# A change to a kernel

A Trainium2 kernel in Tile. Each change is traced through the code before it is run; then its result is given, and at the end why.

## The kernel

This version passes the check below.

~~~python
from contextlib import ExitStack
import concourse.bass as bass
import concourse.tile as tile
from concourse import mybir
from concourse.bass import ts
from concourse.masks import make_identity
from concourse._compat import with_exitstack
F32 = mybir.dt.float32
I32 = mybir.dt.int32
U32 = mybir.dt.uint32
AF = mybir.ActivationFunctionType
ALU = mybir.AluOpType
AX = mybir.AxisListType
P = 128
KW = 4
EPS = 1e-5
FMAX = 3.4028234663852886e38
@with_exitstack
def gated_xattn_moe(
    ctx: ExitStack,
    tc: tile.TileContext,
    x: bass.AP,
    kvT: bass.AP,
    seg: bass.AP,
    g_xattn: bass.AP,
    g_ffn: bass.AP,
    wq: bass.AP,
    wkv: bass.AP,
    wo: bass.AP,
    gw: bass.AP,
    w1: bass.AP,
    b1: bass.AP,
    w2: bass.AP,
    b2: bass.AP,
    out: bass.AP,
    B: int,
    LKV: int,
):
    nc = tc.nc
    NTOK, D = x.shape
    E = b2.shape[0]
    F = b1.shape[1] * P
    NT = NTOK // P
    KD = D // P
    NF = F // P
    H, HD = 16, 16
    TPB = NT // B
    GMAX = 2
    sizes = [2, 2, 1, 1, 1, 1] + [2] * ((NT - 8) // 2)
    GROUPS = [(sum(sizes[:i]), n) for i, n in enumerate(sizes)]
    EDGE = KW - 1
    LKW = LKV + 2 * EDGE
    TOPK = 2
    CAP = NTOK + P
    ROW = D + 2 * E
    NS = (NTOK * TOPK + E * (P - 1)) // P
    PE, SP = mybir.EngineType.PE, mybir.EngineType.SP
    SYNC = mybir.DependencyInfo(mybir.DependencyClass.Sync, mybir.DependencyReason.DATA)
    ORDER = mybir.DependencyInfo(mybir.DependencyClass.NoSync, mybir.DependencyReason.DATA)
    def surely(tiles):
        return max(0, -((E * (P - 1) - TOPK * P * tiles) // P))
    NW = NS - surely(GROUPS[-1][0])
    const = ctx.enter_context(tc.tile_pool(name="const", bufs=1))
    dram = ctx.enter_context(tc.tile_pool(name="dram", bufs=1, space=bass.MemoryType.DRAM))
    near = [dram.tile([P + EDGE, 2 * D], F32, name=f"near{b}") for b in range(B)]
    every = dram.tile([B * LKW, 2 * D], F32, name="every")
    xs = dram.tile([E * CAP + P, ROW], F32, name="xs")
    xv = x.rearrange("(b p j) d -> b p j d", p=P, j=TPB)
    ov = out[0:NTOK].rearrange("(b p j) d -> b p j d", p=P, j=TPB)
    seg_i = const.tile([P, NT], I32, name="seg_i")
    nc.sync.dma_start(out=seg_i, in_=seg)
    src0 = const.tile([P, KD, P], F32, name="src0")
    nc.sync.dma_start(out=src0, in_=kvT[:, :, EDGE : EDGE + P])
    wkv_sb = const.tile([P, KD, 2 * D], F32, name="wkv_sb")
    nc.scalar.dma_start(out=wkv_sb, in_=wkv)
    wq_sb = const.tile([P, KD, D], F32, name="wq_sb")
    wo_sb = const.tile([P, KD, D], F32, name="wo_sb")
    gates = const.tile([P, 2], F32, name="gates")
    nc.scalar.dma_start(out=wq_sb, in_=wq)
    nc.scalar.dma_start(out=gates[:, 0:1], in_=g_xattn.partition_broadcast(P))
    nc.scalar.dma_start(out=gates[:, 1:2], in_=g_ffn.partition_broadcast(P))
    x_sb = const.tile([P, NT, D], F32, name="x_sb")
    for b in range(B):
        nc.sync.dma_start(out=x_sb[:, ts(b, TPB), :], in_=xv[b])
    src_rest = const.tile([P, KD, B - 1, P], F32, name="src_rest")
    for b in range(1, B):
        nc.sync.dma_start(
            out=src_rest[:, :, b - 1, :], in_=kvT[:, :, b * LKW + EDGE : b * LKW + EDGE + P]
        )
    gw_sb = const.tile([P, KD, E], F32, name="gw_sb")
    w2_sb = const.tile([P, E * NF, D], F32, name="w2_sb")
    nc.scalar.dma_start(out=wo_sb, in_=wo)
    nc.scalar.dma_start(out=gw_sb, in_=gw)
    ident = const.tile([P, P], F32, name="ident")
    make_identity(nc, ident)
    all_one = const.tile([P, P], F32, name="all_one")
    nc.vector.memset(all_one, 1.0)
    upto = const.tile([P, P], F32, name="upto")
    nc.gpsimd.affine_select(
        out=upto,
        in_=all_one,
        pattern=[[1, P]],
        compare_op=ALU.is_gt,
        fill=0.0,
        base=0,
        channel_multiplier=-1,
    )
    lowere = const.tile([P, E, E], F32, name="lowere")
    nc.gpsimd.memset(lowere, 0.0)
    for e in range(E):
        nc.gpsimd.memset(lowere[:, e, 0 : e + 1], 1.0)
    def iota_f(name, shape, pattern, base=0, cm=0):
        t_i = const.tile(shape, I32, name=name + "_i")
        nc.gpsimd.iota(t_i, pattern=pattern, base=base, channel_multiplier=cm)
        t_f = const.tile(shape, F32, name=name)
        nc.gpsimd.tensor_copy(t_f, t_i)
        return t_f
    NJ = NTOK // P
    eid = iota_f("eid", [P, E], [[1, E]])
    ebase = iota_f("ebase", [P, E], [[CAP, E]])
    pbase = iota_f("pbase", [P, E], [[CAP, E]], cm=1)
    jfull = iota_f("jfull", [P, NJ], [[P, NJ]], base=P)
    jany = iota_f("jany", [P, NJ], [[P, NJ]], base=1)
    sid = iota_f("sid", [P, NS], [[1, NS]])
    srow = iota_f("srow", [P, NS], [[P, NS]])
    tokid = const.tile([P, NT + 1], I32, name="tokid")
    nc.gpsimd.iota(
        tokid[:, 0:NT].rearrange("p (b j) -> p b j", j=TPB),
        pattern=[[P * TPB, B], [1, TPB]],
        base=0,
        channel_multiplier=TPB,
    )
    nc.gpsimd.iota(tokid[:, NT : NT + 1], pattern=[[0, 1]], base=NTOK, channel_multiplier=1)
    padrow = const.tile([P, ROW], F32, name="padrow")
    nc.gpsimd.memset(padrow, 0.0)
    nc.gpsimd.tensor_copy(
        padrow[:, D:ROW].rearrange("p (e c) -> p e c", c=2)[:, :, 1].bitcast(I32),
        tokid[:, NT : NT + 1].to_broadcast([P, E]),
    )
    seg_f = const.tile([P, NT], F32, name="seg_f")
    nc.vector.tensor_copy(seg_f, seg_i)
    neg = const.tile([P, NT, KW], F32, name="neg")
    for o in range(KW):
        nc.vector.tensor_scalar(
            neg[:, :, KW - 1 - o], seg_f, float(o), -FMAX, ALU.is_lt, ALU.mult
        )
    win = const.tile([P, NT], F32, name="win")
    nc.vector.tensor_scalar(win, seg_f, 0.0, float(LKV - 1 + EDGE), ALU.max, ALU.min)
    top = const.tile([P, 1], F32, name="top")
    nc.vector.tensor_reduce(top, win, AX.X, ALU.max)
    idx_near = const.tile([P, NT], I32, name="idx_near")
    nc.vector.tensor_scalar(idx_near, win, float(P - 1), None, ALU.min)
    idx_every = const.tile([P, NT], I32, name="idx_every")
    for b in range(B):
        nc.vector.tensor_scalar(
            idx_every[:, ts(b, TPB)], win[:, ts(b, TPB)], float(b * LKW), None, ALU.add
        )
    def project(kv, psum, src, n, table, first, name, copy=nc.scalar.copy):
        pkv = psum.tile([P, 2 * D], F32, tag="m", name=f"pkv_{name}")
        for k in range(KD):
            nc.tensor.matmul(
                pkv[0:n], src[:, k, 0:n], wkv_sb[:, k, :], start=(k == 0), stop=(k == KD - 1)
            )
        copy(kv[0:n], pkv[0:n])
        nc.sync.dma_start(out=table[first : first + n, :], in_=kv[0:n])
    def project_near(kv, psum, src, b):
        copy = nc.vector.tensor_copy if b == 0 else nc.scalar.copy
        project(kv, psum, src, P, near[b], EDGE, f"near{b}", copy)
        return nc.sync.dma_start(
            out=near[b][0:EDGE, :].unsqueeze(0),
            in_=kv[0:1, :].unsqueeze(1).to_broadcast([1, EDGE, 2 * D]),
        ).ins
    def gather(out, table, rows, idx):
        nc.gpsimd.indirect_dma_start(
            out=out.rearrange("p o d -> p (o d)"),
            out_offset=None,
            in_=bass.AP(
                tensor=table.tensor,
                offset=table.offset,
                ap=[[2 * D, rows], [1, 2 * D]],
            ),
            in_offset=bass.IndirectOffsetOnAxis(ap=idx, axis=0),
        )
    def gather_near(out, t):
        gather(out, near[t // TPB], P + EDGE, idx_near[:, t : t + 1])
    def moments(mv, x, name):
        st = stat.tile([P, 6], F32, tag="st", name=f"st_{name}")
        nc.vector.bn_stats(st, x)
        nc.vector.bn_aggr(mv, st)
    def rsqrt(pool, mv, rs, nm, n, name):
        v = pool.tile([P, n], F32, tag=f"v{n}", name=f"v_{name}")
        t = pool.tile([P, n], F32, tag=f"nt{n}", name=f"nt_{name}")
        g = nc.vector
        g.tensor_scalar(v, mv[:, :, 1], EPS, None, ALU.add)
        g.tensor_scalar(
            rs.bitcast(I32), v.bitcast(I32), -0.5, float(0x5F3759DF), ALU.mult, ALU.add
        )
        for _ in range(3):
            g.scalar_tensor_tensor(t, rs, -0.5, v, ALU.mult, ALU.mult)
            g.tensor_tensor(t, t, rs, ALU.mult)
            g.scalar_tensor_tensor(rs, t, 1.5, rs, ALU.add, ALU.mult)
        return g.scalar_tensor_tensor(nm, mv[:, :, 0], -1.0, rs, ALU.mult, ALU.mult).ins
    mva = const.tile([P, NT, 2], F32, name="mva")
    rsa = const.tile([P, NT], F32, name="rsa")
    nma = const.tile([P, NT], F32, name="nma")
    def normalise_first(t0, t1):
        for t in range(t0, t1):
            moments(mva[:, t, :], x_sb[:, t, :], f"a{t}")
        tiles = slice(t0, t1)
        rsqrt(stat, mva[:, tiles, :], rsa[:, tiles], nma[:, tiles], t1 - t0, f"a{t0}")
    stat = ctx.enter_context(tc.tile_pool(name="stat", bufs=3))
    far = const.tile([1, 1], I32, name="far")
    with tc.tile_pool(
        name="ps_t", bufs=1, space=bass.MemoryType.PSUM
    ) as ps_t:
        ptop = ps_t.tile([1, P], F32, tag="ptop", name="ptop")
        nc.tensor.transpose(ptop, top, ident)
        far_f = const.tile([1, 1], F32, name="far_f")
        nc.vector.tensor_reduce(far_f, ptop, AX.X, ALU.max)
        nc.vector.tensor_copy(far, far_f)
    far_v = nc.values_load(
        far,
        min_val=0,
        max_val=LKV - 1 + EDGE,
        skip_runtime_bounds_check_because="clipped above",
    )
    def project_all():
        with tc.tile_pool(name="tab", bufs=2) as tab, tc.tile_pool(
            name="ps_t", bufs=2, space=bass.MemoryType.PSUM
        ) as ps_t:
            for b in range(B):
                for r in range(0, LKW, P):
                    n = min(P, LKW - r)
                    first = b * LKW + r
                    src = tab.tile([P, KD, P], F32, tag="src", name=f"src_{first}")
                    nc.sync.dma_start(out=src[:, :, 0:n], in_=kvT[:, :, first : first + n])
                    kv = tab.tile([P, 2 * D], F32, tag="kv", name=f"kv_{first}")
                    project(kv, ps_t, src, n, every, first, f"all{first}")
    def layers(is_near):
        with ExitStack() as inner:
            _layers(inner, is_near)
    def _layers(ctx, is_near):
        def pool(name, bufs, psum=False):
            space = {"space": bass.MemoryType.PSUM} if psum else {}
            return ctx.enter_context(tc.tile_pool(name=name, bufs=bufs, **space))
        keep = pool("keep", 1)
        gat = pool("gat", 3)
        att = pool("att", 2)
        small = pool("small", 3)
        gate = pool("gate", 2)
        ffn = pool("ffn", 3)
        ps_m = pool("ps_m", 3, True)
        ps_q = pool("ps_q", 1, True)
        ps_x = pool("ps_x", 1, True)
        ps_h = pool("ps_h", 2, True)
        ps_y = pool("ps_y", 1, True)
        tg = keep.tile([P, 2], F32, name="tg")
        run = keep.tile([P, NT + 1, E], F32, name="run")
        nc.vector.memset(run[:, 0, :], 0.0)
        scatters, reads = [], []
        def scatter(rows, where):
            i = nc.gpsimd.indirect_dma_start(
                out=xs,
                out_offset=bass.IndirectOffsetOnAxis(ap=where, axis=0),
                in_=rows,
                in_offset=None,
            ).ins
            for other in scatters + reads:
                tc.declare_no_dep(i, other, reason="rows of their own")
            scatters.append(i)
        def reads_rows(i, done):
            for other in scatters[:done]:
                tc.add_manual_dep(i, other.name, SYNC, reason="rows of any scatter so far")
            for other in scatters[done:]:
                tc.declare_no_dep(i, other, reason="rows of their own")
            reads.append(i)
        gathered, ops, seen, scaled, published = {}, {}, {}, {}, {}
        def rows_of(t):
            gt = gat.tile([P, KW, 2 * D], F32, tag="g", name=f"g_{t}")
            if is_near:
                gather_near(gt, t)
            else:
                gather(gt, every, B * LKW, idx_every[:, t : t + 1])
            gathered[t] = gt
        def normalise(dst, t, rs, nm):
            nc.scalar.activation(dst, x_sb[:, t, :], AF.Identity, bias=nm, scale=rs)
        def stage_in(t):
            xn = att.tile([P, D], F32, tag="xn", name=f"xn_{t}")
            normalise(xn, t, rsa[:, t : t + 1], nma[:, t : t + 1])
            px = ps_m.tile([P, KD, P], F32, tag="m", name=f"px_{t}")
            for k in range(KD):
                nc.tensor.transpose(px[:, k, :], xn[:, ts(k, P)], ident)
            xnT = att.tile([P, KD, P], F32, tag="xnT", name=f"xnT_{t}")
            nc.scalar.copy(xnT, px)
            ops[t] = xnT
        def stage_ask(t):
            xnT = ops.pop(t)
            pq = ps_q.tile([P, D], F32, tag="q", name=f"pq_{t}")
            for k in range(KD):
                nc.tensor.matmul(
                    pq, xnT[:, k, :], wq_sb[:, k, :], start=(k == 0), stop=(k == KD - 1)
                )
            ops[t] = pq
        def stage_attend(t):
            pq = ops.pop(t)
            gt = gathered.pop(t)
            prod = att.tile([P, KW, D], F32, tag="prod", name=f"prod_{t}")
            sc = small.tile([P, KW, H], F32, tag="sc", name=f"sc_{t}")
            seen[t] = nc.vector.tensor_tensor(
                prod, pq.unsqueeze(1).to_broadcast([P, KW, D]), gt[:, :, 0:D], ALU.mult
            ).ins
            if t + 1 < NT:
                stage_ask(t + 1)
            first_blocks = t in published and surely(t) <= HURRY
            if first_blocks:
                tc.add_manual_dep(seen[t], scaled[t].name, ORDER, reason="the gate first")
            nc.vector.tensor_reduce(
                sc.rearrange("p o h -> p (o h)"),
                prod.rearrange("p o (h d) -> p (o h) d", d=HD),
                AX.X,
                ALU.add,
            )
            nc.vector.tensor_tensor(
                sc, sc, neg[:, t, :].unsqueeze(2).to_broadcast([P, KW, H]), ALU.add
            )
            mx = small.tile([P, H], F32, tag="mx", name=f"mx_{t}")
            nc.vector.tensor_reduce(mx, sc.rearrange("p o h -> p h o"), AX.X, ALU.max)
            nc.vector.tensor_tensor(
                sc, sc, mx.unsqueeze(1).to_broadcast([P, KW, H]), ALU.subtract
            )
            ex = small.tile([P, KW, H], F32, tag="ex", name=f"ex_{t}")
            nc.scalar.activation(ex, sc, AF.Exp, scale=HD**-0.5)
            sm = small.tile([P, H], F32, tag="sm", name=f"sm_{t}")
            nc.vector.tensor_reduce(sm, ex.rearrange("p o h -> p h o"), AX.X, ALU.add)
            rc = small.tile([P, H], F32, tag="rc", name=f"rc_{t}")
            nc.vector.reciprocal(rc, sm)
            pr = small.tile([P, KW, H], F32, tag="pr", name=f"pr_{t}")
            nc.vector.tensor_tensor(
                pr, ex, rc.unsqueeze(1).to_broadcast([P, KW, H]), ALU.mult
            )
            v = att.tile([P, KW, D], F32, tag="prod", name=f"v_{t}")
            mult = nc.vector.tensor_tensor(
                v.rearrange("p o (h d) -> p o h d", d=HD),
                gt[:, :, D : 2 * D].rearrange("p o (h d) -> p o h d", d=HD),
                pr.unsqueeze(3).to_broadcast([P, KW, H, HD]),
                ALU.mult,
            ).ins
            if first_blocks:
                tc.add_manual_dep(mult, published[t].name, ORDER, reason="the queue first")
            nc.vector.tensor_add(v[:, 0:2, :], v[:, 0:2, :], v[:, 2:4, :])
            ao = att.tile([P, D], F32, tag="ao", name=f"ao_{t}")
            nc.vector.tensor_add(ao, v[:, 0, :], v[:, 1, :])
            ops[t] = ao
        def stage_out(t):
            ao = ops.pop(t)
            pa = ps_m.tile([P, KD, P], F32, tag="m", name=f"pa_{t}")
            for k in range(KD):
                nc.tensor.transpose(pa[:, k, :], ao[:, ts(k, P)], ident)
            aoT = att.tile([P, KD, P], F32, tag="aoT", name=f"aoT_{t}")
            nc.scalar.copy(aoT, pa)
            po = ps_m.tile([P, D], F32, tag="m", name=f"po_{t}")
            for k in range(KD):
                nc.tensor.matmul(
                    po, aoT[:, k, :], wo_sb[:, k, :], start=(k == 0), stop=(k == KD - 1)
                )
            nc.vector.scalar_tensor_tensor(
                x_sb[:, t, :], po, tg[:, 0:1], x_sb[:, t, :], ALU.mult, ALU.add
            )
        def stage_route(g):
            t0, GT = GROUPS[g]
            tiles = slice(t0, t0 + GT)
            b, j = divmod(t0, TPB)
            stores.append(
                nc.sync.dma_start(out=ov[b, :, j : j + GT, :], in_=x_sb[:, tiles, :]).ins
            )
            mv = stat.tile([P, GMAX, 2], F32, tag="mv", name=f"mv_{g}")[:, 0:GT, :]
            rs = stat.tile([P, GMAX], F32, tag="rs", name=f"rs_{g}")[:, 0:GT]
            nm = stat.tile([P, GMAX], F32, tag="nm", name=f"nm_{g}")[:, 0:GT]
            for j in range(GT):
                moments(mv[:, j, :], x_sb[:, t0 + j, :], f"b{t0 + j}")
            scaled[t0 + GT] = rsqrt(stat, mv, rs, nm, GT, f"b{g}")
            row = gate.tile([P, GMAX, ROW], F32, tag="rows", name=f"rows_{g}", bufs=3)[:, 0:GT]
            row_meta = row[:, :, D:ROW].rearrange("p t (e c) -> p t e c", c=2)
            nc.gpsimd.tensor_copy(
                row_meta[:, :, :, 1].bitcast(I32),
                tokid[:, tiles].unsqueeze(2).to_broadcast([P, GT, E]),
            )
            best = gate.tile([P, GMAX, E], F32, tag="best", name=f"best_{g}")[:, 0:GT]
            which = gate.tile([P, GMAX, E], U32, tag="which", name=f"which_{g}")[:, 0:GT]
            pl = ps_m.tile([P, GT, E], F32, tag="m", name=f"pl_{g}")
            for j in range(GT):
                t = t0 + j
                xn = row[:, j, 0:D]
                normalise(xn, t, rs[:, j : j + 1], nm[:, j : j + 1])
                px = ps_m.tile([P, KD, P], F32, tag="m", name=f"px2_{t}")
                for k in range(KD):
                    nc.tensor.transpose(px[:, k, :], xn[:, ts(k, P)], ident)
                xT = att.tile([P, KD, P], F32, tag="xT", name=f"xT_{t}")
                nc.scalar.copy(xT, px)
                for k in range(KD):
                    nc.tensor.matmul(
                        pl[:, j, :],
                        xT[:, k, :],
                        gw_sb[:, k, :],
                        start=(k == 0),
                        stop=(k == KD - 1),
                    )
            for j in range(GT):
                nc.vector.max(best[:, j, :], pl[:, j, :])
                nc.vector.max_index(which[:, j, :], best[:, j, :], pl[:, j, :])
            ex = gate.tile([P, GMAX, E], F32, tag="exg", name=f"exg_{g}")[:, 0:GT]
            nc.vector.tensor_tensor(
                ex, pl, best[:, :, 0:1].to_broadcast([P, GT, E]), ALU.subtract
            )
            hot = gate.tile([P, GMAX, TOPK, E], F32, tag="hot", name=f"hot_{g}")[:, 0:GT]
            nc.vector.tensor_tensor(
                hot,
                which[:, :, 0:TOPK].unsqueeze(3).to_broadcast([P, GT, TOPK, E]),
                eid.unsqueeze(1).unsqueeze(1).to_broadcast([P, GT, TOPK, E]),
                ALU.is_equal,
            )
            pick = gate.tile([P, GMAX, E], F32, tag="pick", name=f"pick_{g}")[:, 0:GT]
            nc.vector.tensor_add(pick, hot[:, :, 0, :], hot[:, :, 1, :])
            for j in range(GT):
                t = t0 + j
                nc.vector.tensor_add(run[:, t + 1, :], run[:, t, :], pick[:, j, :])
            pp = ps_m.tile([P, GT * E], F32, tag="m", name=f"pp_{g}")
            nc.tensor.matmul(
                pp, upto, pick.rearrange("p t e -> p (t e)"), start=True, stop=False
            )
            nc.tensor.matmul(
                pp,
                all_one,
                run[:, tiles, :].rearrange("p t e -> p (t e)"),
                start=False,
                stop=True,
            )
            place = gate.tile([P, GMAX, E], F32, tag="place", name=f"place_{g}")[:, 0:GT]
            nc.vector.tensor_tensor(
                place,
                pp.rearrange("p (t e) -> p t e", e=E),
                ebase.unsqueeze(1).to_broadcast([P, GT, E]),
                ALU.add,
            )
            nc.vector.tensor_tensor(
                hot, hot, place.unsqueeze(2).to_broadcast([P, GT, TOPK, E]), ALU.mult
            )
            pos = gate.tile([P, GMAX, TOPK], I32, tag="pos", name=f"pos_{g}")[:, 0:GT]
            with nc.allow_low_precision("row numbers"):
                nc.vector.tensor_reduce(pos, hot, AX.X, ALU.add)
            nc.scalar.activation(ex, ex, AF.Exp)
            gs = gate.tile([P, GMAX], F32, tag="gs", name=f"gs_{g}")[:, 0:GT]
            nc.vector.tensor_reduce(gs, ex, AX.X, ALU.add)
            nc.vector.reciprocal(gs, gs)
            nc.vector.scalar_tensor_tensor(
                row_meta[:, :, :, 0],
                ex,
                tg[:, 1:2],
                gs.unsqueeze(2).to_broadcast([P, GT, E]),
                ALU.mult,
                ALU.mult,
            )
            for j in range(GT):
                for c in range(TOPK):
                    scatter(row[:, j, :], pos[:, j, c : c + 1])
        ready = []
        done = []
        stores = []
        issued = keep.tile([P, E], F32, name="issued")
        nc.gpsimd.memset(issued, 0.0)
        nextrow = keep.tile([P, E], F32, name="nextrow")
        nc.gpsimd.tensor_copy(nextrow, ebase)
        past = keep.tile([P, NW, E + 2], F32, name="past")
        nc.gpsimd.memset(past[:, :, 0], 1.0)
        nc.gpsimd.tensor_copy(past[:, :, E + 1], srow[:, 0:NW])
        step = keep.tile([P, 2, E + 2], F32, name="step")
        nc.gpsimd.memset(step, 0.0)
        nc.gpsimd.memset(step[:, 0, 1:E], 1.0)
        nc.gpsimd.memset(step[:, 1, E + 1 : E + 2], 1.0)
        base = keep.tile([P, E + 2], F32, name="base")
        nc.gpsimd.memset(base, 0.0)
        nc.gpsimd.memset(base[:, E + 1 : E + 2], float(E * CAP))
        took = keep.tile([P, E + 1], F32, name="took")
        nc.gpsimd.memset(took, 0.0)
        def queue(tiles, w):
            last = tiles == NT
            J = min(w, NJ)
            pn = ps_m.tile([P, E], F32, tag="m", name=f"pn_{tiles}")
            nc.tensor.matmul(pn, all_one, run[:, tiles, :], start=True, stop=True)
            left = gate.tile([P, E], F32, tag="left", name=f"left_{tiles}")
            nc.vector.tensor_tensor(left, pn, issued, ALU.subtract)
            over = gate.tile([P, E, J], F32, tag="over", name=f"over_{tiles}")
            nc.vector.tensor_tensor(
                over,
                left.unsqueeze(2).to_broadcast([P, E, J]),
                (jany if last else jfull)[:, 0:J].unsqueeze(1).to_broadcast([P, E, J]),
                ALU.is_ge,
            )
            new = gate.tile([P, E], F32, tag="new", name=f"new_{tiles}")
            nc.vector.tensor_reduce(new, over, AX.X, ALU.add)
            upb = gate.tile([P, E, E], F32, tag="upb", name=f"upb_{tiles}")
            nc.vector.tensor_tensor(
                upb, lowere, new.unsqueeze(1).to_broadcast([P, E, E]), ALU.mult
            )
            ends = gate.tile([P, E], F32, tag="ends", name=f"ends_{tiles}")
            nc.vector.tensor_reduce(ends, upb, AX.X, ALU.add)
            nc.vector.tensor_tensor(
                past[:, 0:w, 1 : E + 1],
                ends.unsqueeze(1).to_broadcast([P, w, E]),
                sid[:, 0:w].unsqueeze(2).to_broadcast([P, w, E]),
                ALU.is_le,
            )
            first = gate.tile([P, E], F32, tag="first", name=f"first_{tiles}")
            nc.vector.tensor_tensor(first, ends, new, ALU.subtract)
            nc.vector.scalar_tensor_tensor(
                base[:, 1 : E + 1], first, -float(P), nextrow, ALU.mult, ALU.add
            )
            nc.vector.tensor_tensor(
                step[:, 1, 0 : E + 1], base[:, 1 : E + 2], base[:, 0 : E + 1], ALU.subtract
            )
            val = gate.tile([P, w, 2, E + 2], F32, tag="val", name=f"val_{tiles}")
            nc.vector.tensor_tensor(
                val,
                past[:, 0:w, :].unsqueeze(2).to_broadcast([P, w, 2, E + 2]),
                step.unsqueeze(1).to_broadcast([P, w, 2, E + 2]),
                ALU.mult,
            )
            blk = gate.tile([P, w, 2], I32, tag="blk", name=f"blk_{tiles}", bufs=4)
            with nc.allow_low_precision("row numbers"):
                out_blk = nc.vector.tensor_reduce(blk, val, AX.X, ALU.add)
            if last:
                nc.vector.tensor_scalar(
                    blk[:, :, 1], blk[:, :, 1], float(E * CAP), None, ALU.min
                )
                pad_f = gate.tile([P, E], F32, tag="pad_f", name="pad_f")
                nc.vector.tensor_add(pad_f, pn, pbase)
                pad = gate.tile([P, E], I32, tag="pad", name="pad")
                nc.vector.tensor_copy(pad, pad_f)
                for e in range(E):
                    scatter(padrow, pad[:, e : e + 1])
            else:
                nc.vector.tensor_scalar(took[:, 1 : E + 1], ends, float(w), None, ALU.min)
                take = gate.tile([P, E], F32, tag="take", name=f"take_{tiles}")
                nc.vector.tensor_tensor(take, took[:, 1 : E + 1], took[:, 0:E], ALU.subtract)
                nc.vector.scalar_tensor_tensor(
                    issued, take, float(P), issued, ALU.mult, ALU.add
                )
                nc.vector.scalar_tensor_tensor(
                    nextrow, take, float(P), nextrow, ALU.mult, ALU.add
                )
            for i in range(w):
                ready.append((len(ready), blk, i))
                done.append((len(scatters), len(stores)))
            published[tiles] = out_blk.ins
        why = "entries name experts and rows of their regions"
        def fetch(s, blk, i):
            be_v = nc.values_load(
                blk[0:1, i, 0:1],
                engines=[SP],
                min_val=0,
                max_val=E - 1,
                skip_runtime_bounds_check_because=why,
            )
            br_v = nc.values_load(
                blk[0:1, i, 1:2],
                engines=[SP],
                min_val=0,
                max_val=E * CAP,
                skip_runtime_bounds_check_because=why,
            )
            w1s = ffn.tile([P, KD, F], F32, tag="w1s", name=f"w1s_{s}")
            nc.sync.dma_start(
                out=w1s.rearrange("p k f -> p (k f)"), in_=w1[bass.ds(be_v * P, P), :]
            )
            xg = ffn.tile([P, D], F32, tag="xg", name=f"xg_{s}")
            reads_rows(nc.sync.dma_start(out=xg, in_=xs[bass.ds(br_v, P), 0:D]).ins, done[s][0])
            b1s = ffn.tile([P, NF], F32, tag="b1s", name=f"b1s_{s}")
            nc.sync.dma_start(out=b1s, in_=b1[bass.ds(be_v * P, P), :])
            ms = ffn.tile([P, 2], F32, tag="ms", name=f"ms_{s}", bufs=6)
            reads_rows(
                nc.sync.dma_start(
                    out=ms, in_=xs[bass.ds(br_v, P), bass.ds(be_v * 2 + D, 2)]
                ).ins,
                done[s][0],
            )
            b2s = ffn.tile([P, D], F32, tag="b2s", name=f"b2s_{s}")
            nc.sync.dma_start(out=b2s, in_=b2[bass.ds(be_v, 1), :].to_broadcast([P, D]))
            return w1s, xg, b1s, ms, b2s
        def turn(s, xg):
            px = ps_x.tile([P, KD, P], F32, tag="x", name=f"pxg_{s}")
            for k in range(KD):
                nc.tensor.transpose(px[:, k, :], xg[:, ts(k, P)], ident)
            xgT = ffn.tile([P, KD, P], F32, tag="xgT", name=f"xgT_{s}")
            with tc.high_priority():
                nc.vector.tensor_copy(xgT, px)
            return xgT
        def up(s, xgT, w1s, b1s):
            hT = ffn.tile([P, NF, P], F32, tag="hT", name=f"hT_{s}", bufs=2)
            HF = NF // 2
            for half in range(2):
                ph = ps_h.tile([P, HF, P], F32, tag="h", name=f"ph_{s}_{half}")
                for i in range(HF):
                    f = half * HF + i
                    for k in range(KD):
                        nc.tensor.matmul(
                            ph[:, i, :],
                            w1s[:, k, ts(f, P)],
                            xgT[:, k, :],
                            start=(k == 0),
                            stop=(k == KD - 1),
                        )
                for i in range(HF):
                    f = half * HF + i
                    with tc.high_priority():
                        nc.scalar.activation(
                            hT[:, f, :], ph[:, i, :], AF.Silu, bias=b1s[:, f : f + 1]
                        )
            return hT
        def down(s, hT, ms, b2s, blk, i):
            be_v = nc.values_load(
                blk[0:1, i, 0:1],
                engines=[PE],
                min_val=0,
                max_val=E - 1,
                skip_runtime_bounds_check_because=why,
            )
            py = ps_y.tile([P, D], F32, tag="y", name=f"py_{s}")
            for f in range(NF):
                nc.tensor.matmul(
                    py,
                    hT[:, f, :],
                    w2_sb[:, bass.ds(be_v * NF + f, 1), :].rearrange("p o d -> p (o d)"),
                    start=(f == 0),
                    stop=(f == NF - 1),
                )
            yw = ffn.tile([P, D], F32, tag="yw", name=f"yw_{s}", bufs=3)
            with tc.high_priority():
                nc.gpsimd.tensor_scalar(b2s, b2s, ms[:, 0:1], None, ALU.mult)
                nc.vector.scalar_tensor_tensor(yw, py, ms[:, 0:1], b2s, ALU.mult, ALU.add)
            acc = nc.gpsimd.indirect_dma_start(
                out=out,
                out_offset=bass.IndirectOffsetOnAxis(ap=ms[:, 1:2].bitcast(I32), axis=0),
                in_=yw,
                in_offset=None,
                compute_op=ALU.add,
            ).ins
            for other in stores[done[s][1] :]:
                tc.declare_no_dep(acc, other, reason="tokens of later tiles")
        LOOK = 2
        fetched, turned, pending = {}, {}, []
        def block(s):
            for a in range(s, min(s + LOOK, len(ready))):
                if a not in fetched:
                    fetched[a] = fetch(*ready[a])
            if s not in turned:
                turned[s] = turn(s, fetched[s][1])
            w1s, xg, b1s, ms, b2s = fetched[s]
            hT = up(s, turned.pop(s), w1s, b1s)
            if s + 1 in fetched:
                turned[s + 1] = turn(s + 1, fetched[s + 1][1])
            finish()
            pending.append((s, hT, ms, b2s) + ready[s][1:])
        def finish():
            if pending:
                down(*pending.pop())
        AHEAD = 2
        HURRY = 0
        if is_near:
            kv_near = ffn.tile([P, B, 2 * D], F32, tag="w1s", name="kv_near")
            project_near(kv_near[:, 0, :], ps_m, src0, 0)
        normalise_first(0, TPB)
        for t in range(AHEAD):
            rows_of(t)
        stage_in(0)
        stage_ask(0)
        stage_in(1)
        normalise_first(TPB, NT)
        if is_near:
            for b in range(1, B):
                project_near(kv_near[:, b, :], ps_m, src_rest[:, :, b - 1, :], b)
        nc.sync.dma_start(out=xs[E * CAP : E * CAP + P, :], in_=padrow)
        nc.scalar.activation(tg, gates, AF.Tanh)
        ends = {first + n: g for g, (first, n) in enumerate(GROUPS)}
        before = 0
        for i in range(NT + 1):
            if i + AHEAD < NT:
                rows_of(i + AHEAD)
            if i + 1 < NT and i:
                stage_in(i + 1)
            if i >= 1:
                stage_out(i - 1)
            if i in ends:
                stage_route(ends[i])
                if i == NT:
                    queue(i, NS - before)
                elif surely(i):
                    queue(i, surely(i) - before)
                    before = surely(i)
            if i < NT:
                stage_attend(i)
            if i < E // 2:
                for e in (2 * i, 2 * i + 1):
                    load = nc.sync.dma_start(out=w2_sb[:, ts(e, NF), :], in_=w2[ts(e, P), :])
                    tc.add_manual_dep(load.ins, seen[i].name, SYNC, reason="after its rows")
        s = 0
        while s < NS:
            block(s)
            s += 1
        finish()
    with tc.If(far_v < P, preferred_fallthrough_block=True) as cmp:
        layers(True)
    with cmp.Else():
        project_all()
        layers(False)
_INS = ["x", "kvT", "seg", "g_xattn", "g_ffn", "wq", "wkv", "wo", "gw", "w1", "b1", "w2", "b2"]
def kernel(
    x,
    ctx_1024,
    itok_BxS_0_511,
    g_xattn,
    g_ffn,
    L0_xattn_Wq,
    L0_xattn_Wkv,
    L0_xattn_Wo,
    L0_ffn_gate_w,
    L0_ffn_w1,
    L0_ffn_b1,
    L0_ffn_w2,
    L0_ffn_b2,
):
    import numpy as np
    import concourse.bacc as bacc
    from concourse.bass_utils import run_bass_kernel_spmd
    x = np.asarray(x)
    kv_src = np.asarray(ctx_1024)
    B, S, D = x.shape
    LKV = kv_src.shape[1]
    def by_input(w):
        w = np.asarray(w)
        return w.T.reshape(-1, P, w.shape[0]).transpose(1, 0, 2)
    b1 = np.asarray(L0_ffn_b1)
    E = b1.shape[0]
    def by_row(w):
        w = np.asarray(w)
        return w.reshape(E, -1, P, w.shape[2]).transpose(0, 2, 1, 3).reshape(E * P, -1)
    kv_src = np.pad(kv_src, ((0, 0), (KW - 1, KW - 1), (0, 0)), mode="edge")
    data = {
        "x": x.reshape(B * S, D),
        "kvT": kv_src.reshape(B * kv_src.shape[1], -1, P).transpose(2, 1, 0),
        "seg": np.asarray(itok_BxS_0_511).reshape(B, P, -1).transpose(1, 0, 2).reshape(P, -1),
        "g_xattn": np.asarray(g_xattn),
        "g_ffn": np.asarray(g_ffn),
        "wq": by_input(L0_xattn_Wq),
        "wkv": by_input(L0_xattn_Wkv),
        "wo": by_input(L0_xattn_Wo),
        "gw": by_input(L0_ffn_gate_w),
        "w1": by_row(L0_ffn_w1),
        "b1": b1.reshape(E, -1, P).transpose(0, 2, 1).reshape(E * P, -1),
        "w2": by_row(L0_ffn_w2),
        "b2": np.asarray(L0_ffn_b2),
    }
    nc = bacc.Bacc("TRN2", target_bir_lowering=False, num_devices=1)
    arrays, args = {}, []
    for name in _INS:
        a = np.ascontiguousarray(data[name])
        arrays[f"in_{name}"] = a
        args.append(
            nc.dram_tensor(f"in_{name}", a.shape, mybir.dt.from_np(a.dtype), kind="ExternalInput").ap()
        )
    args.append(nc.dram_tensor("out", (B * S + P, D), F32, kind="ExternalOutput").ap())
    with tile.TileContext(nc) as tc:
        gated_xattn_moe(tc, *args, B, LKV)
    r = run_bass_kernel_spmd(nc, [arrays], core_ids=[0])
    return r.results[0]["out"][: B * S].reshape(B, S, D)
~~~

## The check

Each version is built for the chip and then run in the instruction-level simulator with its race detector on. The run must end, and the outputs must be finite and agree with the reference within bounds. A version can fail by a data race, a semaphore race, a deadlock, NaN or inf, wrong values, a read of memory that it has not written, or a refusal by the build. The simulator fills memory that was never written with NaN and refuses most reads of bytes that still belong to an earlier tile. Tile gives a tile its slot at its first write; tiles of one tag take their slots in the order in which the code first writes them, while other ready work may be reordered; a deadlock over slots is found when the kernel is built. The race detector takes semaphore waits and drains, with what follows from them, as order. Queue order serves between TensorE's matmuls and transposes, except in the row-tile case below; on another engine it does not order a compute instruction's write after an earlier compute instruction's read, whatever the distance. It also counts as data races, when nothing orders them, two engines on one PSUM bank and 32-partition quadrant, reads included; two matmuls from different row tiles of one tiling mode into one bank and quadrant; and two Pool instructions in which different Q7 cores both read or both write the same 16 partitions, the cores being counted from each operand's start partition. A wait on an engine's compute instruction covers its earlier compute instructions. Most reads of SBUF or PSUM bytes last written under another tensor's name are refused, padding included.

## Change 1, to the kernel above

~~~diff
--- before.py
+++ after.py
@@ -1,4 +1,5 @@
-from contextlib import ExitStack
+from contextlib import ExitStack, contextmanager
+from itertools import repeat
 import concourse.bass as bass
 import concourse.tile as tile
 from concourse import mybir
@@ -57,6 +58,17 @@
     PE, SP = mybir.EngineType.PE, mybir.EngineType.SP
     SYNC = mybir.DependencyInfo(mybir.DependencyClass.Sync, mybir.DependencyReason.DATA)
     ORDER = mybir.DependencyInfo(mybir.DependencyClass.NoSync, mybir.DependencyReason.DATA)
+    @contextmanager
+    def in_order():
+        traced = nc.cur_bb.bb.instructions
+        old = {i.name for i in traced}
+        yield
+        for i in nc.cur_bb.bb.instructions:
+            if i.name not in old and i.engine == mybir.EngineType.DVE:
+                if order:
+                    tc.add_manual_dep(i, order[-1].name, ORDER, reason="in this order")
+                order.append(i)
+    order = []
     def surely(tiles):
         return max(0, -((E * (P - 1) - TOPK * P * tiles) // P))
     NW = NS - surely(GROUPS[-1][0])
@@ -199,7 +211,7 @@
             g.scalar_tensor_tensor(t, rs, -0.5, v, ALU.mult, ALU.mult)
             g.tensor_tensor(t, t, rs, ALU.mult)
             g.scalar_tensor_tensor(rs, t, 1.5, rs, ALU.add, ALU.mult)
-        return g.scalar_tensor_tensor(nm, mv[:, :, 0], -1.0, rs, ALU.mult, ALU.mult).ins
+        g.scalar_tensor_tensor(nm, mv[:, :, 0], -1.0, rs, ALU.mult, ALU.mult)
     mva = const.tile([P, NT, 2], F32, name="mva")
     rsa = const.tile([P, NT], F32, name="rsa")
     nma = const.tile([P, NT], F32, name="nma")
@@ -237,6 +249,7 @@
                     kv = tab.tile([P, 2 * D], F32, tag="kv", name=f"kv_{first}")
                     project(kv, ps_t, src, n, every, first, f"all{first}")
     def layers(is_near):
+        order.clear()
         with ExitStack() as inner:
             _layers(inner, is_near)
     def _layers(ctx, is_near):
@@ -274,7 +287,8 @@
             for other in scatters[done:]:
                 tc.declare_no_dep(i, other, reason="rows of their own")
             reads.append(i)
-        gathered, ops, seen, scaled, published = {}, {}, {}, {}, {}
+        gathered, ops, seen, mvs = {}, {}, {}, {}
+        group_of = {t: (g, t - t0) for g, (t0, n) in enumerate(GROUPS) for t in range(t0, t0 + n)}
         def rows_of(t):
             gt = gat.tile([P, KW, 2 * D], F32, tag="g", name=f"g_{t}")
             if is_near:
@@ -309,17 +323,13 @@
             seen[t] = nc.vector.tensor_tensor(
                 prod, pq.unsqueeze(1).to_broadcast([P, KW, D]), gt[:, :, 0:D], ALU.mult
             ).ins
-            if t + 1 < NT:
-                stage_ask(t + 1)
-            first_blocks = t in published and surely(t) <= HURRY
-            if first_blocks:
-                tc.add_manual_dep(seen[t], scaled[t].name, ORDER, reason="the gate first")
             nc.vector.tensor_reduce(
                 sc.rearrange("p o h -> p (o h)"),
                 prod.rearrange("p o (h d) -> p (o h) d", d=HD),
                 AX.X,
                 ALU.add,
             )
+            yield
             nc.vector.tensor_tensor(
                 sc, sc, neg[:, t, :].unsqueeze(2).to_broadcast([P, KW, H]), ALU.add
             )
@@ -330,6 +340,7 @@
             )
             ex = small.tile([P, KW, H], F32, tag="ex", name=f"ex_{t}")
             nc.scalar.activation(ex, sc, AF.Exp, scale=HD**-0.5)
+            yield
             sm = small.tile([P, H], F32, tag="sm", name=f"sm_{t}")
             nc.vector.tensor_reduce(sm, ex.rearrange("p o h -> p h o"), AX.X, ALU.add)
             rc = small.tile([P, H], F32, tag="rc", name=f"rc_{t}")
@@ -338,19 +349,19 @@
             nc.vector.tensor_tensor(
                 pr, ex, rc.unsqueeze(1).to_broadcast([P, KW, H]), ALU.mult
             )
+            yield
             v = att.tile([P, KW, D], F32, tag="prod", name=f"v_{t}")
-            mult = nc.vector.tensor_tensor(
+            nc.vector.tensor_tensor(
                 v.rearrange("p o (h d) -> p o h d", d=HD),
                 gt[:, :, D : 2 * D].rearrange("p o (h d) -> p o h d", d=HD),
                 pr.unsqueeze(3).to_broadcast([P, KW, H, HD]),
                 ALU.mult,
-            ).ins
-            if first_blocks:
-                tc.add_manual_dep(mult, published[t].name, ORDER, reason="the queue first")
+            )
             nc.vector.tensor_add(v[:, 0:2, :], v[:, 0:2, :], v[:, 2:4, :])
             ao = att.tile([P, D], F32, tag="ao", name=f"ao_{t}")
             nc.vector.tensor_add(ao, v[:, 0, :], v[:, 1, :])
             ops[t] = ao
+            yield
         def stage_out(t):
             ao = ops.pop(t)
             pa = ps_m.tile([P, KD, P], F32, tag="m", name=f"pa_{t}")
@@ -366,6 +377,10 @@
             nc.vector.scalar_tensor_tensor(
                 x_sb[:, t, :], po, tg[:, 0:1], x_sb[:, t, :], ALU.mult, ALU.add
             )
+            g, j = group_of[t]
+            if j == 0:
+                mvs[g] = stat.tile([P, GMAX, 2], F32, tag="mv", name=f"mv_{g}")
+            moments(mvs[g][:, j, :], x_sb[:, t, :], f"b{t}")
         def stage_route(g):
             t0, GT = GROUPS[g]
             tiles = slice(t0, t0 + GT)
@@ -373,12 +388,10 @@
             stores.append(
                 nc.sync.dma_start(out=ov[b, :, j : j + GT, :], in_=x_sb[:, tiles, :]).ins
             )
-            mv = stat.tile([P, GMAX, 2], F32, tag="mv", name=f"mv_{g}")[:, 0:GT, :]
+            mv = mvs.pop(g)[:, 0:GT, :]
             rs = stat.tile([P, GMAX], F32, tag="rs", name=f"rs_{g}")[:, 0:GT]
             nm = stat.tile([P, GMAX], F32, tag="nm", name=f"nm_{g}")[:, 0:GT]
-            for j in range(GT):
-                moments(mv[:, j, :], x_sb[:, t0 + j, :], f"b{t0 + j}")
-            scaled[t0 + GT] = rsqrt(stat, mv, rs, nm, GT, f"b{g}")
+            rsqrt(stat, mv, rs, nm, GT, f"b{g}")
             row = gate.tile([P, GMAX, ROW], F32, tag="rows", name=f"rows_{g}", bufs=3)[:, 0:GT]
             row_meta = row[:, :, D:ROW].rearrange("p t (e c) -> p t e c", c=2)
             nc.gpsimd.tensor_copy(
@@ -405,6 +418,7 @@
                         start=(k == 0),
                         stop=(k == KD - 1),
                     )
+            yield
             for j in range(GT):
                 nc.vector.max(best[:, j, :], pl[:, j, :])
                 nc.vector.max_index(which[:, j, :], best[:, j, :], pl[:, j, :])
@@ -412,6 +426,7 @@
             nc.vector.tensor_tensor(
                 ex, pl, best[:, :, 0:1].to_broadcast([P, GT, E]), ALU.subtract
             )
+            nc.scalar.activation(ex, ex, AF.Exp)
             hot = gate.tile([P, GMAX, TOPK, E], F32, tag="hot", name=f"hot_{g}")[:, 0:GT]
             nc.vector.tensor_tensor(
                 hot,
@@ -435,20 +450,7 @@
                 start=False,
                 stop=True,
             )
-            place = gate.tile([P, GMAX, E], F32, tag="place", name=f"place_{g}")[:, 0:GT]
-            nc.vector.tensor_tensor(
-                place,
-                pp.rearrange("p (t e) -> p t e", e=E),
-                ebase.unsqueeze(1).to_broadcast([P, GT, E]),
-                ALU.add,
-            )
-            nc.vector.tensor_tensor(
-                hot, hot, place.unsqueeze(2).to_broadcast([P, GT, TOPK, E]), ALU.mult
-            )
-            pos = gate.tile([P, GMAX, TOPK], I32, tag="pos", name=f"pos_{g}")[:, 0:GT]
-            with nc.allow_low_precision("row numbers"):
-                nc.vector.tensor_reduce(pos, hot, AX.X, ALU.add)
-            nc.scalar.activation(ex, ex, AF.Exp)
+            yield
             gs = gate.tile([P, GMAX], F32, tag="gs", name=f"gs_{g}")[:, 0:GT]
             nc.vector.tensor_reduce(gs, ex, AX.X, ALU.add)
             nc.vector.reciprocal(gs, gs)
@@ -460,9 +462,24 @@
                 ALU.mult,
                 ALU.mult,
             )
+            yield
+            place = gate.tile([P, GMAX, E], F32, tag="place", name=f"place_{g}")[:, 0:GT]
+            nc.vector.tensor_tensor(
+                place,
+                pp.rearrange("p (t e) -> p t e", e=E),
+                ebase.unsqueeze(1).to_broadcast([P, GT, E]),
+                ALU.add,
+            )
+            nc.vector.tensor_tensor(
+                hot, hot, place.unsqueeze(2).to_broadcast([P, GT, TOPK, E]), ALU.mult
+            )
+            pos = gate.tile([P, GMAX, TOPK], I32, tag="pos", name=f"pos_{g}")[:, 0:GT]
+            with nc.allow_low_precision("row numbers"):
+                nc.vector.tensor_reduce(pos, hot, AX.X, ALU.add)
             for j in range(GT):
                 for c in range(TOPK):
                     scatter(row[:, j, :], pos[:, j, c : c + 1])
+            yield
         ready = []
         done = []
         stores = []
@@ -527,7 +544,7 @@
             )
             blk = gate.tile([P, w, 2], I32, tag="blk", name=f"blk_{tiles}", bufs=4)
             with nc.allow_low_precision("row numbers"):
-                out_blk = nc.vector.tensor_reduce(blk, val, AX.X, ALU.add)
+                nc.vector.tensor_reduce(blk, val, AX.X, ALU.add)
             if last:
                 nc.vector.tensor_scalar(
                     blk[:, :, 1], blk[:, :, 1], float(E * CAP), None, ALU.min
@@ -551,7 +568,6 @@
             for i in range(w):
                 ready.append((len(ready), blk, i))
                 done.append((len(scatters), len(stores)))
-            published[tiles] = out_blk.ins
         why = "entries name experts and rows of their regions"
         def fetch(s, blk, i):
             be_v = nc.values_load(
@@ -664,7 +680,6 @@
             if pending:
                 down(*pending.pop())
         AHEAD = 2
-        HURRY = 0
         if is_near:
             kv_near = ffn.tile([P, B, 2 * D], F32, tag="w1s", name="kv_near")
             project_near(kv_near[:, 0, :], ps_m, src0, 0)
@@ -687,17 +702,25 @@
                 rows_of(i + AHEAD)
             if i + 1 < NT and i:
                 stage_in(i + 1)
-            if i >= 1:
-                stage_out(i - 1)
-            if i in ends:
-                stage_route(ends[i])
+            attend = stage_attend(i) if i < NT else repeat(None)
+            route = stage_route(ends[i]) if i in ends else repeat(None)
+            with in_order():
+                next(attend)
+                next(attend)
+                if i + 1 < NT:
+                    stage_ask(i + 1)
+                if i:
+                    stage_out(i - 1)
+                next(route)
+                next(attend)
+                next(attend)
+                for _ in range(3):
+                    next(route)
                 if i == NT:
                     queue(i, NS - before)
                 elif surely(i):
                     queue(i, surely(i) - before)
                     before = surely(i)
-            if i < NT:
-                stage_attend(i)
             if i < E // 2:
                 for e in (2 * i, 2 * i + 1):
                     load = nc.sync.dma_start(out=w2_sb[:, ts(e, NF), :], in_=w2[ts(e, P), :])
~~~

### Trace

1. Hunks in order.
- Imports: `contextmanager`, `repeat`.
- `in_order()`: chains each newly traced DVE instruction behind `order[-1]` with a NoSync edge; list `order`.
- `rsqrt` returns nothing.
- `layers` clears `order`.
- `scaled`, `published` go; `mvs`, `group_of` come.
- `stage_attend` becomes a generator with four yields; `stage_ask(t + 1)` and two ORDER edges leave it. Tags `prod`, `sc`, `ex`, `q`.
- `stage_out` gains `moments` into tag `mv` (pool `stat`, 3 slots).
- `stage_route` becomes a generator with four yields; `mv` comes from `mvs`; Exp of `ex` moves up; `place`, `pos` move down. Tag `m` (pool `ps_m`, 3 slots).
- `queue` drops `out_blk`; `HURRY` goes.
- Main loop: attend, ask, out, route and queue interleave inside `in_order()`; the test `if i in ends` no longer guards `queue`.

2. Generator counts. `next(attend)` is called four times, against four yields. `next(route)` is called 1 + 3 times, against four yields. Neither raises StopIteration, and each body runs to its last line. `seen[i]` is set by the first `next(attend)`, before the `w2_sb` load uses it.

3. Dictionary `ops`. Trip i: `stage_in(i+1)` sets `ops[i+1]`; attend pops `ops[i]` (pq, set by `stage_ask(i)` in the trip before, or in the prologue for 0); ask replaces `ops[i+1]`; `stage_out(i-1)` pops the ao set at the end of trip i-1. Every pop finds its key.

4. `mvs`. Groups are (0,2), (2,2), (4,1), (5,1), (6,1), (7,1), then pairs. Trip 1 runs `stage_out(0)` and creates `mv_0`; trip 2 runs `stage_out(1)`, then the first `next(route)` pops `mvs[0]`. The generator body starts only at that `next`, after `stage_out`. Columns 0:GT are all written, each after the update of `x_sb[:, t, :]`. One `mv` is live at a time.

5. Does the unguarded `queue` run on new trips? The sizes are not printed. Divisibility of `E * (P - 1) - TOPK * P * tiles` gives surely(t) = max(0, 2t - floor(127E/128)); `nc.vector.max` fills `best` of width E with the top 8, so E = 8 and surely(t) = max(0, 2t - 7). surely(4) = 1, surely(5) = 3, surely(6) = 5, surely(7) = 7, surely(8) = 9. `ends` holds 2, 4, 5, 6, 7, 8, then 10, 12, ... when NT > 8. With NT = 8, every i from 4 to 8 is in `ends` and nothing changes. With NT > 8, trip 9 is not in `ends` yet surely(9) = 11, so `queue(9, 2)` is traced.

6. What `queue(9, 2)` would read: `nc.tensor.matmul(pn, all_one, run[:, tiles, :], ...)`, that is `run[:, 9, :]`. Its writer is `tensor_add(run[:, t + 1, :], ...)` with t = 8, in the route of group (8,2), traced in trip 10. `memset(run[:, 0, :], 0.0)` covers column 0 only. For NT > 8 this is a read of unwritten bytes. So NT decides.

7. NT from the constants of the passing code.
- `pkv` is `[P, 2 * D]` fp32 from one matmul, so 2D ≤ 512; H × HD = 256 gives D = 256, KD = 2.
- `kv_near` is `[P, B, 2 * D]` under tag `w1s`, whose tiles are `[P, KD, F]`. `ph` is `[P, HF, P]` in one bank (banks 3+1+1+2+1 = 8), so HF ≤ 4, F ≤ 1024; equal size 512·B = 2·1024 suggests B = 4.
- `blk` has `bufs=4`, and its readers (`fetch`, `down`) are traced only after the loop. With NT = 8 the calls are at i = 4, 5, 6, 7, 8: five tiles. That exceeds four slots, but the readers of `blk_4` (one block, w = 1) do not depend on later queues, so Tile may run them early and free the slot. The count does not fix NT.
- `sizes` is written as `[2, 2, 1, 1, 1, 1] + [2] * ((NT - 8) // 2)`. For NT = 8 the tail term would be dead code. `NW = NS - surely(GROUPS[-1][0])` and `queue(i, NS - before)` fit either size.
- SBUF: `w2_sb` is 8·8·256·4 = 64 KiB; `x_sb` is NT KiB; both NT = 8 and NT = 16 fit.
- The input name `itok_BxS_0_511` and `ctx_1024` do not give S. `normalise_first(0, TPB)` then `stage_in(1)` needs TPB ≥ 2; the store `ov[b, :, j : j + GT, :]` needs even TPB.
The shapes in `setup_inputs` are not printed. The single-tile groups at 4–7 sit where the first sure blocks appear (`HURRY`, "the queue first"), followed by pairs, which reads as a schedule for NT > 8, for instance B = 4, S = 512, NT = 16.

8. Order of failure for NT = 16. Trip 9: `run[:, 9, :]` is read by TensorE with no earlier writer traced; the trip-10 write comes after it as a write-after-read that Tile orders. The tile `run` has its slot from the memset. Pool `keep` opens after `ps_t`/`tab` close; on the near path its SBUF bytes held no earlier tile. The read is of memory never written, on every schedule. The read itself is the first reportable event; lost blocks could follow, since `before` advances to 11 while NS stays fixed.

9. Could the chain deadlock at build, earlier? Tag `q`, one slot: `pq_{i+1}` is written after the `prod` multiply releases `pq_i`, and that multiply is first in the chain of trip i. Tag `prod`, two slots: `prod_i` is freed by the reduce, `v_i` by the add into `ao_i`. Tag `ao`, two slots: `ao_{i-1}` is read by the transposes of `stage_out(i-1)` before `ao_i` is written.
Tag `m`, three slots, trip 2: `px_3` (freed by ACT), `pa_1` (ACT), `po_1` (DVE, before route), `px2_0`, `pl_0`, `px2_1`: at most `pl_0` held while attend finishes, with no `m` tile needed by attend. Then `pp_0` with `pl_0` freed by the subtract; `pn` after `place`. Three slots suffice, and the chain follows trace order throughout the loop.
Tag `blk`: `blk_8` needs a slot freed by the readers of an earlier `blk` tile, such as `blk_4`; those readers are the `values_load`s in `fetch` and `down`, which depend only on `blk` and lie outside the chain. They can run, so no cycle forms, though the extra odd-trip tiles tighten it.

10. `in_order` mechanics. `nc.cur_bb.bb.instructions` is a builder internal; edges point backwards in trace order, and `order.clear()` keeps them within one branch. No verdict rests on this.

11. Moved Exp: `ex` is written by the subtract, rewritten in place by ACT, read by `gs` later; Tile orders these on one tile. The removed ORDER edges were NoSync and carried no wait. `done` still counts scatters traced before each `queue`.

12. Weighing. The one fault is the lost guard on `queue`: at trip 9 the `pn` matmul reads `run[:, 9, :]` before any writer, certain whenever NT > 8, which the `sizes` line points to. A slot deadlock or a builder refusal of the chain is only possible and not shown. If NT is 8 the version should pass. The forecast is a read of unwritten memory.

Verdict before the run: it reads memory that it has not written, or goes out of bounds (chance of passing: 17 in 100).

### Result

The version read memory that it had not written, or went out of bounds.

~~~text
RuntimeError: Attempt to read data for sbuf tensor run_220 (id: 48) accessed memory that's uninitialized
~~~

## Trying a fix

Steps 5 and 6 found this fault. The tensor `run_220` (id: 48) is the tile `run`; its likely reader is the `pn` matmul of `queue(9, 2)`, before the route of group (8, 2) writes column 9. `queue` must again run only where `i in ends`.

~~~diff
--- before.py
+++ after.py
@@ -719,5 +719,5 @@
                 if i == NT:
                     queue(i, NS - before)
-                elif surely(i):
+                elif i in ends and surely(i):
                     queue(i, surely(i) - before)
                     before = surely(i)
~~~

Every `queue` now follows the route that writes its `run` column, the last queue too, since `NT` is itself in `ends`. `before` moves only when blocks are published. No tile or slot is added. The remaining risk is a fault hidden by the early read, such as a data race or wrong values. Both generators reach their last yield, so a pass is likely. Chance of passing: 84 in 100.

The patched version passed the check.

The run confirms that the guard removes the read that stopped the simulator, and that no second fault fails the check; it names no reader, and the patched version was not run on a chip. The patch cures the fault and adds no ordering edge. It gives up only the calls of `queue` on trips that end no group, which the passing kernel never made. Both branches under one `if i in ends:` would serve too.

## Why change 1 failed

In the passing kernel both branches that call `queue` stood under `if i in ends:`, after the `stage_route` of the group that ends at `i`. That guard kept each call behind the `tensor_add` that fills its column of `run`. The change drops that guard, so `elif surely(i):` is tested on every trip.

The deciding rule is that a read sees only writes traced before it; Tile does not move a later write in front of it.

A chip would be harmed too (not run). `pn` would sum stale bytes, which decide `new` and `blk`. Each such trip spends 2 of the NS blocks on rows that may not be scattered yet, or on no expert.

The trace in hindsight. Steps 5, 6 and 8 decided it, and they hold.

E = 8 (step 5), and B = 4 and NT > 8 (step 7), were inferred, since the input shapes are not printed; D = 256 follows from the printed H and HD. The result supports NT > 8. The runs also settle steps 9 and 10: the build accepted the chain and found no deadlock, and the patched version, which keeps the chain, passed.

To carry over. When a loop is restructured and a call leaves an `if` that enclosed it, list the trips on which it newly runs and find, for each index it reads, the writer traced before it.
